# Last block's layer-3 operand: the high/low float32r split shared between the Scalar and Vector engines, with a semaphore for the Scalar share

A Trainium2 kernel in raw Bass, reviewed for correctness before it was run.

## The reference

~~~python
import numpy as np
import jax
import jax.numpy as jnp
def _softmax(x, axis=-1):
    return jax.nn.softmax(x, axis=axis)
def _gelu(x):
    return jax.nn.gelu(x, approximate=True)
def _silu(x):
    return jax.nn.silu(x)
def _sigmoid(x):
    return jax.nn.sigmoid(x)
def _layernorm(x, axis=-1, eps=1e-05):
    m = jnp.mean(x, axis=axis, keepdims=True)
    v = jnp.var(x, axis=axis, keepdims=True)
    return (x - m) / jnp.sqrt(v + eps)
def _scatter_add(tgt, idx, src, axis=0):
    return tgt.at[idx].add(src)
def _segment_sum(src, seg, n):
    return jax.ops.segment_sum(src, seg, n)
kernel_name = 'mk_gnn_resnorm_d2_gnn_r32_81ebd7'
def setup_inputs(seed: int=0):
    np.random.seed(seed)
    _w = jnp.asarray
    def _rec_inputs():
        import jax
        import jax.numpy as jnp
        _gk = jax.random.key(seed)
        x = -0.0002117 + 1 * jax.random.normal(jax.random.fold_in(_gk, 1), (3125, 256), jnp.float32)
        _s = jax.random.randint(jax.random.fold_in(_gk, 2), (25000,), 0, 3125, jnp.int32)
        _d = jax.random.randint(jax.random.fold_in(_gk, 3), (25000,), 0, 3125, jnp.int32)
        _loop = jnp.arange(3125, dtype=jnp.int32)
        src = jnp.concatenate([_s, _d, _loop])
        dst = jnp.concatenate([_d, _s, _loop])
        _o = jnp.argsort(dst, stable=True)
        src = src[_o]
        dst = dst[_o]
        edge_attr_64 = 0.000279952 + 1.00013 * jax.random.normal(jax.random.fold_in(_gk, 12), (53125, 64), jnp.float32)
        edge_weight = jax.random.uniform(jax.random.fold_in(_gk, 14), (53125,), jnp.float32, 0.0, 0.03125)
        return (x, src, dst, edge_attr_64, edge_weight)
    x, src, dst, edge_attr_64, edge_weight = _rec_inputs()
    def _L0_gnn_setup():
        import jax, jax.numpy as jnp
        import numpy as np
        N_NODES = 3125
        N_EDGES = 100000
        DIM = 256
        LEAKY_SLOPE = 0.2
        EPS = 1e-12
        key = jax.random.key(seed)
        ks = jax.random.split(key, 8)
        embeddings = jax.random.normal(ks[0], (N_NODES, DIM), dtype=jnp.float32)
        edge_src = jax.random.randint(ks[1], (N_EDGES,), 0, N_NODES, dtype=jnp.int32)
        edge_dst = jax.random.randint(ks[2], (N_EDGES,), 0, N_NODES, dtype=jnp.int32)
        edge_val = jax.random.uniform(ks[3], (N_EDGES,), dtype=jnp.float32) / 32.0
        scale = 1.0 / np.sqrt(DIM)
        W1 = jax.random.normal(ks[4], (DIM, DIM), dtype=jnp.float32) * scale
        b1 = jax.random.normal(ks[5], (DIM,), dtype=jnp.float32) * 0.01
        W2 = jax.random.normal(ks[6], (DIM, DIM), dtype=jnp.float32) * scale
        b2 = jax.random.normal(ks[7], (DIM,), dtype=jnp.float32) * 0.01
        return {'embeddings': embeddings, 'edge_src': edge_src, 'edge_dst': edge_dst, 'edge_val': edge_val, 'W1': W1, 'b1': b1, 'W2': W2, 'b2': b2}
    _L0_gnn_all = _L0_gnn_setup()
    _L0_gnn_in = {k: v for k, v in _L0_gnn_all.items() if k in ('W1', 'b1', 'W2', 'b2')}
    del _L0_gnn_all
    def _L1_gnn_setup():
        import jax, jax.numpy as jnp
        import numpy as np
        N = 3125
        E = 10000
        CIN = 256
        EDIM = 64
        EEMB = 256
        H = 1024
        LN_EPS = 1e-05
        def _ln(x, g, b):
            m = jnp.mean(x, axis=-1, keepdims=True)
            v = jnp.var(x, axis=-1, keepdims=True)
            return (x - m) * jax.lax.rsqrt(v + LN_EPS) * g + b
        key = jax.random.key(seed)
        ks = jax.random.split(key, 16)
        def w(k, i, o):
            return (jax.random.normal(k, (i, o), jnp.float32) / np.sqrt(i)).astype(jnp.float32)
        return {'x': jax.random.normal(ks[0], (N, CIN), jnp.float32), 'edge_index': jax.random.randint(ks[1], (2, E), 0, N, dtype=jnp.int64), 'edge_attr': jax.random.normal(ks[2], (E, EDIM), jnp.float32), 'eps': jnp.float32(0.0), 'ee_w1': w(ks[3], EDIM, EEMB), 'ee_b1': jnp.zeros((EEMB,), jnp.float32), 'ee_w2': w(ks[4], EEMB, CIN), 'ee_b2': jnp.zeros((CIN,), jnp.float32), 'w1': w(ks[5], CIN, H), 'b1': jnp.zeros((H,), jnp.float32), 'g1': jnp.ones((H,), jnp.float32), 'be1': jnp.zeros((H,), jnp.float32), 'w2': w(ks[6], H, H), 'b2': jnp.zeros((H,), jnp.float32), 'g2': jnp.ones((H,), jnp.float32), 'be2': jnp.zeros((H,), jnp.float32), 'w3': w(ks[7], H, CIN), 'b3': jnp.zeros((CIN,), jnp.float32), 'bn_g': jnp.ones((CIN,), jnp.float32), 'bn_b': jnp.zeros((CIN,), jnp.float32)}
    _L1_gnn_all = _L1_gnn_setup()
    _L1_gnn_in = {k: v for k, v in _L1_gnn_all.items() if k in ('eps', 'ee_w1', 'ee_b1', 'ee_w2', 'ee_b2', 'w1', 'b1', 'g1', 'be1', 'w2', 'b2', 'g2', 'be2', 'w3', 'b3', 'bn_g', 'bn_b')}
    del _L1_gnn_all
    return {'x': x, 'src': src, 'dst': dst, 'edge_attr_64': edge_attr_64, 'edge_weight': edge_weight, 'L0_gnn_W1': _L0_gnn_in['W1'], 'L0_gnn_b1': _L0_gnn_in['b1'], 'L0_gnn_W2': _L0_gnn_in['W2'], 'L0_gnn_b2': _L0_gnn_in['b2'], 'L1_gnn_eps': _L1_gnn_in['eps'], 'L1_gnn_ee_w1': _L1_gnn_in['ee_w1'], 'L1_gnn_ee_b1': _L1_gnn_in['ee_b1'], 'L1_gnn_ee_w2': _L1_gnn_in['ee_w2'], 'L1_gnn_ee_b2': _L1_gnn_in['ee_b2'], 'L1_gnn_w1': _L1_gnn_in['w1'], 'L1_gnn_b1': _L1_gnn_in['b1'], 'L1_gnn_g1': _L1_gnn_in['g1'], 'L1_gnn_be1': _L1_gnn_in['be1'], 'L1_gnn_w2': _L1_gnn_in['w2'], 'L1_gnn_b2': _L1_gnn_in['b2'], 'L1_gnn_g2': _L1_gnn_in['g2'], 'L1_gnn_be2': _L1_gnn_in['be2'], 'L1_gnn_w3': _L1_gnn_in['w3'], 'L1_gnn_b3': _L1_gnn_in['b3'], 'L1_gnn_bn_g': _L1_gnn_in['bn_g'], 'L1_gnn_bn_b': _L1_gnn_in['bn_b']}
def reference(x, src, dst, edge_attr_64, edge_weight, L0_gnn_W1, L0_gnn_b1, L0_gnn_W2, L0_gnn_b2, L1_gnn_eps, L1_gnn_ee_w1, L1_gnn_ee_b1, L1_gnn_ee_w2, L1_gnn_ee_b2, L1_gnn_w1, L1_gnn_b1, L1_gnn_g1, L1_gnn_be1, L1_gnn_w2, L1_gnn_b2, L1_gnn_g2, L1_gnn_be2, L1_gnn_w3, L1_gnn_b3, L1_gnn_bn_g, L1_gnn_bn_b):
    import jax
    import jax.numpy as jnp
    def _L0_gnn_ref(embeddings, edge_src, edge_dst, edge_val, W1, b1, W2, b2):
        import jax, jax.numpy as jnp
        import numpy as np
        N_NODES = 3125
        N_EDGES = 100000
        DIM = 256
        LEAKY_SLOPE = 0.2
        EPS = 1e-12
        ego_emb = embeddings @ W1.T + b1
        messages = edge_val[:, None] * embeddings[edge_src]
        neighbor_emb = jax.ops.segment_sum(messages, edge_dst, num_segments=embeddings.shape[0])
        interaction_emb = neighbor_emb * embeddings
        side_emb = (neighbor_emb + interaction_emb) @ W2.T + b2
        out = ego_emb + side_emb
        out = jnp.where(out >= 0, out, LEAKY_SLOPE * out)
        norm = jnp.sqrt(jnp.sum(out * out, axis=1, keepdims=True))
        return out / jnp.maximum(norm, EPS)
    def _L1_gnn_ref(x, edge_index, edge_attr, eps, ee_w1, ee_b1, ee_w2, ee_b2, w1, b1, g1, be1, w2, b2, g2, be2, w3, b3, bn_g, bn_b):
        import jax, jax.numpy as jnp
        import numpy as np
        N = 3125
        E = 10000
        CIN = 256
        EDIM = 64
        EEMB = 256
        H = 1024
        LN_EPS = 1e-05
        def _ln(x, g, b):
            m = jnp.mean(x, axis=-1, keepdims=True)
            v = jnp.var(x, axis=-1, keepdims=True)
            return (x - m) * jax.lax.rsqrt(v + LN_EPS) * g + b
        n = x.shape[0]
        sl = jnp.arange(n, dtype=edge_index.dtype)
        ei = jnp.concatenate([edge_index, jnp.stack([sl, sl], axis=0)], axis=1)
        ea = jnp.concatenate([edge_attr, jnp.zeros((n, edge_attr.shape[1]), edge_attr.dtype)], axis=0)
        src, dst = (ei[0], ei[1])
        e = jax.nn.relu(ea @ ee_w1 + ee_b1) @ ee_w2 + ee_b2
        msg = x[src] + e
        agg = jax.ops.segment_sum(msg, dst, num_segments=n)
        h = (1.0 + eps) * x + agg
        h = jax.nn.relu(_ln(h @ w1 + b1, g1, be1))
        h = jax.nn.relu(_ln(h @ w2 + b2, g2, be2))
        y = h @ w3 + b3
        out = x + y
        out = _ln(out, bn_g, bn_b)
        return jax.nn.relu(out)
    edge_index = jnp.stack([src, dst])
    x = _layernorm(x + _L0_gnn_ref(x, src, dst, edge_weight, L0_gnn_W1, L0_gnn_b1, L0_gnn_W2, L0_gnn_b2), axis=-1)
    x = _layernorm(x + _L1_gnn_ref(x, edge_index, edge_attr_64, L1_gnn_eps, L1_gnn_ee_w1, L1_gnn_ee_b1, L1_gnn_ee_w2, L1_gnn_ee_b2, L1_gnn_w1, L1_gnn_b1, L1_gnn_g1, L1_gnn_be1, L1_gnn_w2, L1_gnn_b2, L1_gnn_g2, L1_gnn_be2, L1_gnn_w3, L1_gnn_b3, L1_gnn_bn_g, L1_gnn_bn_b), axis=-1)
    return x
_drawn_inputs = setup_inputs
def setup_inputs(seed=0):
    import zlib
    import numpy as np
    out = dict(_drawn_inputs(seed))
    spreads = {'L1_gnn_ee_b1': (0.0, 0.281),
     'L1_gnn_ee_b2': (0.0, 0.1),
     'L1_gnn_b1': (0.0, 2.0),
     'L1_gnn_g1': (1.0, 0.2),
     'L1_gnn_be1': (0.0, 0.332),
     'L1_gnn_b2': (0.0, 0.1),
     'L1_gnn_g2': (1.0, 0.2),
     'L1_gnn_be2': (0.0, 0.301),
     'L1_gnn_b3': (0.0, 0.1),
     'L1_gnn_bn_g': (1.0, 0.2),
     'L1_gnn_bn_b': (0.0, 0.1)}
    factors = {'edge_weight': 8.0,
     'L0_gnn_b1': 64.0,
     'L0_gnn_W2': 8.0,
     'L0_gnn_b2': 64.0,
     'L0_gnn_W1': 5.928}
    for name, (base, spread) in spreads.items():
        noise = np.random.default_rng([zlib.crc32(name.encode()), seed]).standard_normal(out[name].shape)
        drawn = base * np.exp(spread * noise) if base else spread * noise
        out[name] = jnp.asarray(drawn.astype(out[name].dtype))
    for name, factor in factors.items():
        out[name] = (out[name] * factor).astype(out[name].dtype)
    return out
~~~

## The kernel before

This version passed the check below.

Parts that the change does not touch are left out, as marked.

~~~python
from contextlib import ExitStack
import concourse.bass as bass
from concourse import mybir
F32 = mybir.dt.float32
F32R = mybir.dt.float32r
I32 = mybir.dt.int32
ALU = mybir.AluOpType
ACT = mybir.ActivationFunctionType
AX_X = mybir.AxisListType.X
N, E, D, ED, H = 3125, 53125, 256, 64, 1024
P = 128
BLOCKS = -(-N // P)
TILES = E // N
LAST_ROWS = N - (BLOCKS - 1) * P
LAST_TILES = -(-E // P) - (BLOCKS - 1) * TILES
ROWS_PADDED = BLOCKS * P
EDGES_PADDED = BLOCKS * TILES * P
EDGES = [1, 4]
PAIRS = [(0, 2), (2, 2), (4, 2), (6, 2), (8, 2), (10, 2), (12, 2), (14, 2), (16, 1)]
NP = len(PAIRS)
LAST_PAIRS = LAST_TILES // 2
ABSENT = (BLOCKS - 2) * P
ZERO_ROW = ROWS_PADDED
assert LAST_TILES % 2 == 0
LEAD = 3
AHEAD = 4
ENDING = 3
CHUNKS = [(0, 6), (6, 6), (12, 5)]
KD = D // 128
KH = H // 128
ROWS, LOW = 33, 32
LN_EPS = 1e-5
NORM_EPS = 1e-12
SLOPE = 0.2
SUMS = 10
# ... lines 36 to 66 left out
OH_SLOTS = TILES + 2 * EDGES[-1]
OH_GROUPS = [(0, 0), (1, 1), (2, 3), (4, 5), (6, 8), (9, 9)]
# ... lines 69 to 113 left out
def gnn_program(nc, x, xT, src, dst, weight, attrT, w1T, w2T, bias01, bias02, eps_in, ee_w1, ee_b1row, ee_b1,
                ee_w2, ee_b2, m_w1, m_b1, m_g1, m_be1, m_w2, m_b2, m_g2, m_be2, m_w3, m_b3, bn_g, bn_b,
                ident_in, out):
    x1_dram = nc.dram_tensor("x1_dram", (ROWS_PADDED, D), F32).ap()
    hbase_dram = nc.dram_tensor("hbase_dram", (ROWS_PADDED, D), F32).ap()
    table_dram = nc.dram_tensor("table_dram", (ROWS_PADDED + 1, 2 * D), F32).ap()
    with ExitStack() as keep:
        def sb(name, shape, dt, ctx=keep):
            return ctx.enter_context(nc.sbuf_tensor(name, shape, dt))
        def psum(name, shape, ctx):
            return ctx.enter_context(nc.psum_tensor(name, shape, F32))
        def sem(name, ctx=keep):
            return ctx.enter_context(nc.semaphore(name))
# ... lines 127 to 139 left out
        with ExitStack() as ca:
# ... lines 141 to 234 left out
            DD = 11
            DA = 5
            X_READ, TABLE_MADE, HB_MADE = 4, 10, 11
            N_CONST = 16 * 14
# ... lines 239 to 258 left out
        with ExitStack() as cb:
            def s2(name, shape, dt):
                return sb(name, shape, dt, cb)
            def m2(name):
                return sem(name)
            def place(address):
# ... lines 265 to 269 left out
            w1_low = s2("w1_low", [128, KD, H], F32R)
            w2_low = s2("w2_low", [128, KH, H], F32R)
            w3_low = s2("w3_low", [128, KH, D], F32R)
            w1_high = s2("w1_high", [128, KD, H], F32R)
            a1 = s2("a1", [128, 2, KH, P], F32R)
            ident_r = s2("ident_r", [P, P], F32R)
            place(raw_base + 8 * 4 * D)
            bias = s2("bias", [P, 2 * H + D], F32)
            w3_high = s2("w3_high", [128, KH, D], F32R)
            a2 = s2("a2", [128, 2, KH, P], F32R)
            aF = [s2(f"aF{n}", [128, KH, P], F32) for n in range(2)]
            zn = s2("zn", [P, H], F32)
            hT = s2("hT", [128, 2, KD * P], F32R)
            counts = hT[:, 1, :]
            bng, bnb = s2("bng", [P, D], F32), s2("bnb", [P, D], F32)
            place(msg_base + 8 * 16 * D)
            w2_high = s2("w2_high", [128, KH, H], F32R)
            source_oh = w2_high[:, 3:5, :].rearrange("p a (j n) -> p (a j) n", n=2 * P)
            place(msg_base + 16 * 16 * D)
            assert nc.sbuf_base + LAST_TILES * 8 * D <= early_end
            grow = s2("grow", [P, TILES, 2 * D], F32R)
            zero2 = s2("zero2", [P, P], F32)
            zrow = s2("zrow", [P, D], F32)
            hbx = s2("hbx", [P, D], F32)
            x1f = s2("x1f", [P, D], F32)
            h = s2("h", [P, D], F32)
            t = s2("t", [P, D], F32)
            v = s2("v", [P, D], F32)
            g1, be1 = s2("g1", [128, KH], F32), s2("be1", [128, KH], F32)
            g2, be2 = s2("g2", [128, KH], F32), s2("be2", [128, KH], F32)
            idx2 = [s2(f"idx2_{c}", [P, m], I32) for c, (_, m) in enumerate(CHUNKS)]
            bs = [s2(f"bs{n}", [P, 2, 6], F32) for n in range(2)]
            mv = [s2(f"mv{n}", [P, 8], F32) for n in range(2)]
            fs = s2("fs", [P, 6], F32)
            fm = s2("fm", [P, 8], F32)
            assert nc.sbuf_base <= stores_base
            ps_s = psum("ps_s", [P, 512], cb)
            ps_z = [psum(f"ps_z{n}", [P, 2, 512], cb) for n in range(2)]
            ps_tr = psum("ps_tr", [128, 2, 512], cb)
            ps_y = psum("ps_y", [P, 512], cb)
            consts2 = m2("consts2")
            bias_in = [m2(f"bias_in{layer}") for layer in range(3)]
            w_high, w_copied, w_ready = m2("w_high"), m2("w_copied"), m2("w_ready")
            prep2 = m2("prep2")
            z_open = [[m2(f"z_open{n}_{half}") for half in range(2)] for n in range(2)]
            y_open = m2("y_open")
            banks_written = m2("banks_written")
            rebased = m2("rebased")
            split_high = [m2(f"split_high{n}") for n in range(2)]
            idx2_ready = [m2(f"idx2_ready{c}") for c in range(3)]
            got = [m2(f"got{j}") for j in range(TILES)]
            hb_in, x1_in, x1_last_in = m2("hb_in"), m2("x1_in"), m2("x1_last_in")
            oh2_ready = m2("oh2_ready")
            sum_done = m2("sum_done")
            h_half, h_ready = m2("h_half"), m2("h_ready")
            h_turned = m2("h_turned")
            hT_high, hT_ready = m2("hT_high"), m2("hT_ready")
            z_done = [m2(f"z_done{n}") for n in range(2)]
            ln = [m2(f"ln{n}") for n in range(2)]
            std = [m2(f"std{n}") for n in range(2)]
            zn_ready = [[m2(f"zn_ready{n}_{half}") for half in range(2)] for n in range(2)]
            turned2 = [m2(f"turned2_{n}") for n in range(2)]
            relu_out = [m2(f"relu_out{n}") for n in range(2)]
            a_ready = [m2(f"a_ready{n}") for n in range(2)]
            y_done = m2("y_done")
            fin = m2("fin")
            fstd = m2("fstd")
            out_stored = m2("out_stored")
            FIRST_Z, LATE_Z = 5, 6
            AHEAD_GROUPS = 3
            SPLIT_SUM = 3
            LATE = 1
            LATE_SUM = 6
            LAST_SUM = SUMS - 1
            LN = 5
            FIN = 11
            X1_READ = 7
            pieces = [(w1_raw[:, k, :], w1_high[:, k, :], w1_low[:, k, :]) for k in range(KD)]
            pieces += [(w2_raw[:, k, :], w2_high[:, k, :], w2_low[:, k, :]) for k in range(KH)]
            pieces += [tuple(w[:, k:k + KH // 2, :] for w in (w3_raw, w3_high, w3_low)) for k in (0, KH // 2)]
            N_SPLIT = len(pieces)
            HALVES = 2 * N_SPLIT
            LAYER_1, LAYER_2 = 2 * KD, 2 * (KD + KH)
            assert HALVES == LAYER_2 + 4
            def flat(part, half):
                if len(part.shape) == 3:
                    part = part.rearrange("p a b -> p (a b)")
                return part[:, half * 512:(half + 1) * 512]
            LAST = BLOCKS - 1
            def half_bank(m):
                if m < 2:
                    return ps_z[0][:, m, :]
                if m < 14:
                    return (ps_z[1][:, 0, :], ps_z[1][:, 1, :], ps_y[:, :], ps_tr[:, 1, :])[(m - 2) % 4]
                return (ps_y[:, :], ps_z[0][:, 0, :], ps_z[0][:, 1, :])[(m - 14) % 3]
            def half_bank_free(m):
                if m < 6:
# ... lines 367 to 370 left out
            def a_of(layer, p):
                if isinstance(p, int) and (layer, p) in ((0, LAST), (1, LAST - 1)):
                    return (a2, a1)[layer]
                return (a1, a2)[layer]
            def z_of(layer, p):
                return ps_z[0] if layer == 1 and isinstance(p, int) and p == LAST else ps_z[layer]
# ... lines 377 to 716 left out
        def _(pe):
# ... lines 718 to 737 left out
            def near_step(path, b, c, bank):
# ... lines 739 to 743 left out
                if 2 <= c <= NP - 1:
                    pe.wait_ge(message, NP * b + c + 1)
                elif c == 1:
                    pe.wait_ge(message, NP * b + 2)
                elif c == SUMS - 1:
                    pe.wait_ge(message, NP * (b + 1) + (path.edge + 1) // 2)
                for j in range(j0, j0 + m):
# ... lines 751 to 759 left out
            def products(b, part):
                k = part % KD
                if part < KD:
# ... lines 763 to 769 left out
                    pe.matmul(ps_d[:, 0:D], xTb[:, k, :], w1T_sb[:, k, :], start=False, stop=False)
                elif part < 2 * KD:
                    if k == 0:
                        pe.wait_ge(sT_ready, b + 1)
# ... lines 774 to 777 left out
                else:
                    if k == 0 and edge_bank(b) is ps_w:
                        after(pe, dd_of, b - 1, HB_MADE)
                    elif k == 0:
                        pe.wait_ge(message, NP * (BLOCKS - 1) + b - (BLOCKS - 3) + 1)
                    if k == 0:
# ... lines 784 to 856 left out
            def second_stage():
# ... lines 858 to 892 left out
                def first_step(path, c):
# ... lines 894 to 901 left out
                    if c == 1:
                        mm.then_inc(sum_done, 2)
                    elif c > 1:
                        mm.then_inc(sum_done, 1)
                    else:
# ... lines 907 to 918 left out
                def turn_h(path, b):
                    pe.wait_ge(h_ready, b + 1)
                    wait(pe, relu_out[0 if path.skewed else 1], 2 * b)
                    for k in range(KD):
                        mm = pe.transpose(ps_tr[:, 0, k * P:(k + 1) * P], h[:, k * 128:(k + 1) * 128], ident[:, :])
# ... lines 924 to 929 left out
                def layer1(b, n):
# ... lines 931 to 934 left out
                    for k in range(KD):
                        mm = three(ps_z[0][:, n, :], [hT[:, a, k * P:(k + 1) * P] for a in range(2)],
                                   [w[:, k, cols] for w in (w1_high, w1_low)], k == KD - 1)
                    mm.then_inc(z_done[0], 1)
                def layer2(b, n, first=0, end=KH):
                    if first == 0:
# ... lines 941 to 947 left out
                    if end == KH:
                        mm.then_inc(z_done[1], 1)
                def layer2_with(b, n, w):
                    cols = slice(n * 512, (n + 1) * 512)
# ... lines 952 to 959 left out
                    else:
                        for k in range(KH):
                            mm = pe.matmul(ps_z[1][:, n, :], a1[:, 0, k, :], w[:, k, cols], start=False,
                                           stop=k == KH - 1, skip_group_check=True)
                        mm.then_inc(z_done[1], 1)
                def layer3(b, half):
                    if half == 0:
# ... lines 967 to 973 left out
                def turn_z(path, layer, b, half, free=None):
                    if free:
                        pe.wait_ge(relu_out[free[0]], 2 * free[1] + half + 1)
                    elif layer == 0:
                        pe.wait_ge(hT_ready, b + 1)
                        wait(pe, relu_out[1], 2 * (b - 1) + half + 1)
                    else:
                        pe.wait_ge(relu_out[0], 2 * b + half + 1)
                        if path.skewed and exists(b + 1):
                            pe.wait_ge(hT_ready, b + 2)
# ... lines 984 to 1063 left out
                def last_blocks(path):
# ... lines 1065 to 1082 left out
                    pe.wait_ge(y_open, BLOCKS)
                    for quarter in range(4):
                        pe.wait_ge(a_ready[1], 2 * LAST + quarter + 1)
                        for k in range(2 * quarter, 2 * quarter + 2):
                            mm = three(ps_y[:, 0:D], [a2[:, a, k, :] for a in range(2)],
                                       [w[:, k, :] for w in (w3_high, w3_low)], k == KH - 1)
                    mm.then_inc(y_done, 1)
# ... lines 1090 to 1140 left out
        def _(act):
# ... lines 1142 to 1146 left out
            def weight_highs(first, end):
                for whole, high_part, _ in pieces[first:end]:
                    act.activation(high_part, whole, ACT.Copy).then_inc(w_high, 1)
            def highs(path, q, n, k):
                j0, m = PAIRS[k]
                wait(act, summed, path.slot_free(q, k))
                for j in range(j0, j0 + m):
                    act.wait_ge(gathered[j], 16 * (q + (2 if path is General else 1)))
                    act.activation(msg[:, j, 0, 0:D], raw[:, j, :], ACT.Copy,
                                   scale=w_sb[:, tile_cols(n, j)])
                act.wait_ge(edge_net, NP * q + k + 1)
# ... lines 1158 to 1160 left out
            def turned(b):
                act.wait_ge(s_turned, b + 1)
                wait(act, edge_dense, b)
                act.activation(sT[:, :], ps_t[:, 0:4 * P], ACT.Copy).then_inc(sT_ready, 1)
            def leak(b):
                act.wait_ge(dense, b + 1)
                after(act, dd_of, b - 1, 1)
                act.activation(ol[:, :], ps_d[:, 0:D], ACT.Copy, scale=SLOPE).then_inc(da_of(b)[0], 1)
            def norm(b):
                made, at = da_of(b)
# ... lines 1171 to 1177 left out
            def table_high(b, par):
                after(act, dd_of, b, 9)
                act.activation(table[par][:, 0, :], tb[:, :], ACT.Copy).then_inc(da_of(b)[0], 1)
            def near_block(path, b, par):
                for s in range(NP):
# ... lines 1183 to 1195 left out
            def near_program(path):
# ... lines 1197 to 1221 left out
                act.wait_ge(counted, 1)
                act.activation(counts, ps_sum[1][:, 0:2 * P], ACT.Copy).then_inc(counts_copied, 1)
                weight_highs(2, 6)
            def general_program():
# ... lines 1226 to 1237 left out
            def second_stage():
# ... lines 1239 to 1243 left out
                def open_z(layer, b, n):
                    wait(act, zn_ready[layer][n], b)
                    at = layer * H + n * 512
                    act.activation(ps_z[layer][:, n, :], bias[:, at:at + 512], ACT.Copy)\
                       .then_inc(z_open[layer][n], 1)
                def open_y(b):
                    wait(act, fin, FIN * (b - 1) + 1)
                    act.activation(ps_y[:, 0:D], bias[:, 2 * H:2 * H + D], ACT.Copy).then_inc(y_open, 1)
                def h_high(b):
                    act.wait_ge(h_turned, b + 1)
                    wait(act, z_done[0], 2 * b)
                    act.activation(hT[:, 0, :], ps_tr[:, 0, 0:KD * P], ACT.Copy).then_inc(hT_high, 1)
                def deviation(layer, b):
                    act.wait_ge(ln[layer], LN * b + 3)
                    act.activation(mv[layer][:, 2:3], mv[layer][:, 1:2], ACT.Sqrt, bias=ln_eps[:, :])\
                       .then_inc(std[layer], 1)
                def normalize(layer, b, free=None):
                    act.wait_ge(ln[layer], LN * (b + 1))
                    if free:
                        act.wait_ge(turned2[free[0]], 2 * (free[1] + 1))
                    elif layer == 0:
                        wait(act, turned2[1], 2 * b)
                    else:
# ... lines 1267 to 1269 left out
                def relu(layer, b, half):
# ... lines 1271 to 1274 left out
                    for c in range(4):
                        k = 4 * half + c
                        ins = act.activation(aF[layer][:, k, :], ps_tr[:, half, c * P:(c + 1) * P], ACT.Relu,
                                             bias=bb[:, k:k + 1], scale=gg[:, k:k + 1])
                    ins.then_inc(relu_out[layer], 1)
                def finish_std(b, n):
                    act.wait_ge(fin, FIN * b + (3, 9)[n])
# ... lines 1282 to 1288 left out
                    if exists(i):
                        h_high(i)
                    if exists(i - 2):
                        finish_std(i - 2, 1)
                    if exists(i - 1):
                        deviation(1, i - 1)
                        normalize(1, i - 1)
                        if exists(i):
                            open_z(1, i, 0)
                        relu(1, i - 1, 0)
                    if exists(i):
                        deviation(0, i)
                        normalize(0, i)
                    if exists(i - 1):
                        relu(1, i - 1, 1)
                    if exists(i):
                        relu(0, i, 0)
                        relu(0, i, 1)
                        if exists(i - 1):
                            open_z(1, i, 1)
                        if exists(i + 1):
                            open_z(0, i + 1, 0)
                            open_z(0, i + 1, 1)
                def late_iteration(i):
                    if i == 1:
                        act.wait_ge(bias_in[2], 16)
                    h_high(i)
                    deviation(1, i - 1)
                    normalize(1, i - 1)
                    open_z(1, i, 0)
                    relu(1, i - 1, 0)
                    deviation(0, i)
                    normalize(0, i)
                    relu(1, i - 1, 1)
                    open_y(i - 1)
                    if exists(i - 2):
                        finish_std(i - 2, 0)
                    relu(0, i, 0)
                    relu(0, i, 1)
                    open_z(1, i, 1)
                    open_z(0, i + 1, 0)
                    open_z(0, i + 1, 1)
                    if exists(i - 2):
                        finish_std(i - 2, 1)
                def last_relu():
                    def high_quarter(quarter):
                        ks = slice(2 * quarter, 2 * quarter + 2)
                        act.wait_ge(relu_out[1], 2 * LAST + quarter + 1)
                        act.activation(a2[:, 0, ks, :], aF[1][:, ks, :], ACT.Copy).then_inc(split_high[1], 1)
                    act.wait_ge(z_done[1], 2 * BLOCKS)
                    for k in range(KH):
                        if k % 4 == 0:
                            act.wait_ge(turned2[1], 2 * LAST + k // 4 + 1)
                        ins = act.activation(aF[1][:, k, :], ps_tr[:, k // 4, (k % 4) * P:(k % 4 + 1) * P], ACT.Relu,
                                             bias=be2[:, k:k + 1], scale=g2[:, k:k + 1])
                        if k % 2 == 1:
                            ins.then_inc(relu_out[1], 1)
                        elif k > 0:
                            high_quarter(k // 2 - 1)
                        if k == 4:
                            finish_std(LAST - 1, 0)
                    high_quarter(3)
                def open_last(n):
                    act.wait_ge(zn_ready[0][n], BLOCKS)
                    at = H + n * 512
                    act.activation(z_of(1, LAST)[:, n, :], bias[:, at:at + 512], ACT.Copy).then_inc(z_open[1][n], 1)
                def last_blocks():
                    h_high(LAST)
                    open_y(LAST - 1)
                    finish_std(LAST - 2, 0)
                    finish_std(LAST - 2, 1)
                    deviation(0, LAST)
                    normalize(0, LAST, (1, LAST - 2))
                    open_last(0)
                    relu(0, LAST, 0)
                    relu(0, LAST, 1)
                    open_last(1)
                    deviation(1, LAST - 1)
                    normalize(1, LAST - 1, (0, LAST))
                    relu(1, LAST - 1, 0)
                    relu(1, LAST - 1, 1)
                    deviation(1, LAST)
                    normalize(1, LAST, (1, LAST - 1))
                    open_y(LAST)
                    last_relu()
                    finish_std(LAST - 1, 1)
                    finish_std(LAST, 0)
                    finish_std(LAST, 1)
                def first_block():
                    act.wait_ge(bias_in[0], 16)
                    act.wait_ge(w_ready, 2)
                    open_z(0, 0, 0)
                    open_z(0, 0, 1)
                    weight_highs(6, 8)
                    h_high(0)
                    weight_highs(8, N_SPLIT)
                    act.wait_ge(w_ready, 12)
                    act.wait_ge(bias_in[1], 16)
                    open_z(1, 0, 0)
                    open_z(1, 0, 1)
                    act.wait_ge(consts2, 96)
                    deviation(0, 0)
                    normalize(0, 0)
                    relu(0, 0, 0)
                    relu(0, 0, 1)
                    act.wait_ge(w_ready, HALVES)
                    open_z(0, 1, 0)
                    open_z(0, 1, 1)
                def near_program(path):
                    first_block()
# ... lines 1399 to 1435 left out
        def _(dve):
# ... lines 1437 to 1519 left out
            def tail(b, n, par, lag=1):
                made, at = dd_of(b)
                act_made, act_at = da_of(b)
                if n == 1:
                    dve.wait_ge(dense, b + 1)
                    dve.wait_ge(act_made, act_at + 1)
                    ins = dve.tensor_tensor(o[:, :], ps_d[:, 0:D], ol[:, :], ALU.max)
                elif n == 2:
                    dve.wait_ge(act_made, act_at + 3)
                    ins = dve.tensor_scalar(st[:, 2:3], st[:, 1:2], NORM_EPS, None, ALU.max)
                elif n == 3:
                    dve.wait_ge(made, at + 2)
                    ins = dve.reciprocal(st[:, 3:4], st[:, 2:3])
                elif n == X_READ:
                    dve.wait_ge(made, at + 3)
                    dve.wait_ge(xr_in, 16 * (b + 1))
                    ins = dve.scalar_tensor_tensor(y[:, :], o[:, :], st[:, 3:4], xr[:, :], ALU.mult, ALU.add)
                elif n == 5:
                    dve.wait_ge(made, at + 4)
                    ins = dve.bn_stats(bn6[:, :], y[:, :])
                elif n == 6:
                    dve.wait_ge(made, at + 5)
                    dve.nop(nofuse=True)
                    ins = dve.bn_aggr(st[:, 3:5], bn6[:, :])
                elif n == 7:
                    dve.wait_ge(act_made, act_at + 4)
                    ins = dve.reciprocal(st[:, 6:7], st[:, 5:6])
                elif n == 8:
                    dve.wait_ge(made, at + 7)
                    wait(dve, x1_stored, 16 * (b - lag))
                    wait(dve, table_stored, 16 * (b - lag))
                    ins = dve.tensor_scalar(x1[par][:, :], y[:, :], st[:, 3:4], st[:, 6:7], ALU.subtract, ALU.mult)
                elif n == 9:
                    dve.wait_ge(made, at + 8)
                    ins = dve.tensor_tensor(tb[:, :], x1[par][:, :], eb2[:, :], ALU.add)
                elif n == TABLE_MADE:
                    dve.wait_ge(act_made, act_at + DA)
                    ins = dve.tensor_tensor(table[par][:, 1, :], tb[:, :], table[par][:, 0, :].bitcast(F32),
# ... lines 1558 to 1673 left out
            def second_stage():
# ... lines 1675 to 1707 left out
                    dve.tensor_tensor(h[:, :], ps_s[:, 0:D], hbx[:, :], ALU.add).then_inc(h_half, 1)
                    dve.wait_ge(h_half, loaded)
                    dve.tensor_tensor(h[:, :], ps_s[:, D:2 * D], h[:, :], ALU.add).then_inc(h_ready, 1)
                def h_low(b):
                    dve.wait_ge(hT_high, b + 1)
                    dve.tensor_tensor(hT[:, 1, :], ps_tr[:, 0, 0:KD * P], hT[:, 0, :].bitcast(F32), ALU.subtract)\
                       .then_inc(hT_ready, 1)
                def stats(layer, b, n):
                    dve.wait_ge(z_done[layer], 2 * b + n + 1)
                    dve.bn_stats(bs[layer][:, n, :], z_of(layer, b)[:, n, :]).then_inc(ln[layer], 1)
                def aggregate(out_, in_, s, value):
                    dve.wait_ge(s, value)
                    dve.nop(nofuse=True)
                    dve.bn_aggr(out_, in_).then_inc(s, 1)
                def norm_scalars(layer, b):
                    m = mv[layer]
                    dve.wait_ge(std[layer], b + 1)
                    dve.reciprocal(m[:, 3:4], m[:, 2:3]).then_inc(ln[layer], 1)
                    dve.wait_ge(ln[layer], LN * b + 4)
                    dve.scalar_tensor_tensor(m[:, 4:5], m[:, 0:1], -1.0, m[:, 3:4], ALU.mult, ALU.mult)\
                       .then_inc(ln[layer], 1)
                def normalize(layer, b, free=None):
                    if free:
                        dve.wait_ge(turned2[free[0]], 2 * (free[1] + 1))
                    elif layer == 0:
                        wait(dve, turned2[1], 2 * b)
                    else:
                        dve.wait_ge(turned2[0], 2 * (b + 1))
                    m = mv[layer]
                    dve.tensor_scalar(zn[:, 512:H], z_of(layer, b)[:, 1, :], m[:, 0:1], m[:, 3:4], ALU.subtract,
                                      ALU.mult).then_inc(zn_ready[layer][1], 1)
                def split(layer, b, half):
                    a = a_of(layer, b)
                    if a is not (a1, a2)[layer]:
                        if layer == 0:
                            dve.wait_ge(y_done, LAST - 1)
                        else:
                            dve.wait_ge(z_done[1], 2 * LAST)
                    elif layer == 0:
                        wait(dve, z_done[1], 2 * b)
                    else:
                        wait(dve, y_done, b)
                    ks = slice(4 * half, 4 * half + 4)
                    dve.wait_ge(relu_out[layer], 2 * b + half + 1)
                    dve.tensor_copy(a[:, 0, ks, :], aF[layer][:, ks, :]).then_inc(split_high[layer], 1)
                    dve.wait_ge(split_high[layer], 2 * b + half + 1)
                    dve.tensor_tensor(a[:, 1, ks, :], aF[layer][:, ks, :], a[:, 0, ks, :].bitcast(F32), ALU.subtract)\
                       .then_inc(a_ready[layer], 1)
                def last_low(quarter):
                    ks = slice(2 * quarter, 2 * quarter + 2)
                    dve.wait_ge(split_high[1], 2 * LAST + quarter + 1)
                    dve.tensor_tensor(a2[:, 1, ks, :], aF[1][:, ks, :], a2[:, 0, ks, :].bitcast(F32), ALU.subtract)\
                       .then_inc(a_ready[1], 1)
                def step(b, n, ins):
                    ins.then_inc(fin, 1)
                    dve.wait_ge(fin, FIN * b + n)
                def x1_of(b):
                    return hbx if isinstance(b, int) and b == LAST else x1f
                def finish1(b):
                    dve.wait_ge(y_done, b + 1)
                    if x1_of(b) is hbx:
                        dve.wait_ge(x1_last_in, 16)
                    else:
                        dve.wait_ge(x1_in, 16 * (b + 1))
                    step(b, 1, dve.tensor_tensor(t[:, :], ps_y[:, 0:D], x1_of(b)[:, :], ALU.add))
                    step(b, 2, dve.bn_stats(fs[:, :], t[:, :]))
                    aggregate(fm[:, 0:2], fs[:, :], fin, FIN * b + 2)
                    dve.wait_ge(fin, FIN * b + 3)
                    dve.scalar_tensor_tensor(t[:, :], t[:, :], fm[:, 0:1], bng[:, :], ALU.subtract, ALU.mult)\
                       .then_inc(fin, 1)
                def finish2(b, first=5, end=10):
                    if first == 5:
                        dve.wait_ge(fstd, 2 * b + 1)
                        step(b, 5, dve.reciprocal(fm[:, 6:7], fm[:, 2:3]))
                        step(b, 6, dve.scalar_tensor_tensor(v[:, :], t[:, :], fm[:, 6:7], bnb[:, :], ALU.mult,
                                                            ALU.add))
                    if end == 10:
                        step(b, 7, dve.scalar_tensor_tensor(v[:, :], v[:, :], 0.0, x1_of(b)[:, :], ALU.max, ALU.add))
                        step(b, 8, dve.bn_stats(fs[:, :], v[:, :]))
                        aggregate(fm[:, 4:6], fs[:, :], fin, FIN * b + 8)
                def finish3(b):
                    dve.wait_ge(fstd, 2 * b + 2)
                    step(b, 10, dve.reciprocal(fm[:, 7:8], fm[:, 3:4]))
                    wait(dve, out_stored, 16 * b)
                    dve.tensor_scalar(res[:, :], v[:, :], fm[:, 4:5], fm[:, 7:8], ALU.subtract, ALU.mult)\
                       .then_inc(fin, 1)
                def iteration(path, i):
                    if exists(i - 2):
                        finish1(i - 2)
                    if exists(i + 1) and exists(i):
                        for group in range(AHEAD_GROUPS, len(OH_GROUPS)):
                            near_oh(path, i + 1, group)
                    if exists(i):
                        h_low(i)
                    if exists(i - 2):
                        finish2(i - 2)
                    if exists(i - 1):
                        stats(1, i - 1, 0)
                    if exists(i - 2):
# ... lines 1807 to 1835 left out
                    stats(1, i - 1, 0)
                    stats(1, i - 1, 1)
                    scalars(1, i - 1)
                    normalize(1, i - 1)
                    if exists(i - 2):
                        finish1(i - 2)
                    stats(0, i, 0)
                    stats(0, i, 1)
                    scalars(0, i)
                    normalize(0, i)
                    for group in range(4, len(OH_GROUPS)):
                        near_oh(path, i + 1, group)
                    split(1, i - 1, 0)
                    split(1, i - 1, 1)
                    split(0, i, 0)
                    split(0, i, 1)
                    if exists(i - 2):
                        finish2(i - 2)
                        finish3(i - 2)
                    take_h(i + 1, SUMS * (i + 2), i + 1)
                    for group in range(AHEAD_GROUPS):
                        near_oh(path, i + 2, group)
                def scalars(layer, b):
                    aggregate(mv[layer][:, 0:2], bs[layer][:, :, :], ln[layer], LN * b + 2)
                    norm_scalars(layer, b)
                def last_blocks():
                    finish1(LAST - 2)
                    h_low(LAST)
                    finish2(LAST - 2)
                    stats(1, LAST - 1, 0)
                    finish3(LAST - 2)
                    stats(0, LAST, 0)
                    stats(0, LAST, 1)
                    scalars(0, LAST)
                    normalize(0, LAST, (1, LAST - 2))
                    split(0, LAST, 0)
                    stats(1, LAST - 1, 1)
                    aggregate(mv[1][:, 0:2], bs[1][:, :, :], ln[1], LN * (LAST - 1) + 2)
                    split(0, LAST, 1)
                    norm_scalars(1, LAST - 1)
                    normalize(1, LAST - 1, (0, LAST))
                    stats(1, LAST, 0)
                    split(1, LAST - 1, 0)
                    split(1, LAST - 1, 1)
                    stats(1, LAST, 1)
                    scalars(1, LAST)
                    normalize(1, LAST, (1, LAST - 1))
                    finish1(LAST - 1)
                    last_low(0)
                    last_low(1)
                    finish2(LAST - 1, 5, 7)
                    last_low(2)
                    finish2(LAST - 1, 7, 10)
                    last_low(3)
                    finish3(LAST - 1)
                    finish1(LAST)
                    finish2(LAST)
                    finish3(LAST)
                def first_block(path):
                    weight_lows_from_copies(0, 8)
                    take_h(0, SUMS, 0)
                    weight_lows_from_copies(8, 10)
                    h_low(0)
                    weight_lows_from_copies(10, 13)
                    stats(0, 0, 0)
                    weight_lows_from_copies(13, 14)
                    stats(0, 0, 1)
                    scalars(0, 0)
                    normalize(0, 0)
                    near_oh(path, 1, 0)
                    near_oh(path, 1, 1)
                    weight_lows_from_copies(14, 15)
                    split(0, 0, 0)
                    split(0, 0, 1)
                    weight_lows_from_copies(15, LAYER_2)
                    for group in range(2, len(OH_GROUPS)):
                        near_oh(path, 1, group)
                    weight_lows_from_copies(LAYER_2, HALVES)
                    dve.wait_ge(consts2, 96)
                    take_h(1, 2 * SUMS, 1)
                def near_program(path):
                    first_block(path)
                    for i in range(1, LATE + 1):
                        late_iteration(path, i)
                    with dve.Fori(LATE + 1, BLOCKS - 2) as i:
                        iteration(path, i)
                    iteration(path, LAST - 1)
                    last_blocks()
                def general_program():
                    enter()
                    weight_lows(0, N_SPLIT)
                    dve.wait_ge(consts2, 96)
                    dve.tensor_scalar(dst_f[:, :, :], dst_f[:, :, :], float(ROWS_PADDED), None, ALU.add).then_inc(rebased, 1)
                    dve.wait_ge(rebased, 1)
                    def general_block(b):
                        with dve.Fori(0, BLOCKS) as n:
                            q = b * BLOCKS + n
                            for k, (j0, m) in enumerate(PAIRS):
                                dve.wait_ge(sum_done, NP * q + k + 1)
                                equal(dve, oh[:, j0:j0 + m, :], lane[:, P:2 * P], dst2[:, tile_cols(n, j0, m)], m)\
                                    .then_inc(oh2_ready, 1)
                        dve.wait_ge(oh2_ready, NP * BLOCKS * (b + 1))
# ... lines 1938 to 1996 left out
def kernel(**inputs):
# ... lines 1998 to 2001 left out
    for name, a in build_arrays(inputs).items():
        arrays[f"in_{name}"] = a
        args.append(nc.dram_tensor(f"in_{name}", a.shape, mybir.dt.from_np(a.dtype), kind="ExternalInput").ap())
    args.append(nc.dram_tensor("out", (N, D), F32, kind="ExternalOutput").ap())
# ... lines 2006 to 2008 left out
~~~

## The change

The final block's second-layer activations must be split into a float32r high part and a residual low part, a quarter at a time, before the last layer-3 matmuls. The Scalar engine made all four high parts, those of quarters 0 to 2 between its Relu steps, which delayed the Relus. The change gives the high parts of quarters 0 and 1 to the Vector engine (`last_split`) and keeps quarters 2 and 3 on the Scalar engine. Those two are counted on a new semaphore, `last_high`, so the Relus run with less interruption and the matmuls can start sooner.

~~~diff
--- before.py
+++ after.py
@@ -314,8 +314,9 @@
             z_open = [[m2(f"z_open{n}_{half}") for half in range(2)] for n in range(2)]
             y_open = m2("y_open")
             banks_written = m2("banks_written")
             rebased = m2("rebased")
+            last_high = m2("last_high")
             split_high = [m2(f"split_high{n}") for n in range(2)]
             idx2_ready = [m2(f"idx2_ready{c}") for c in range(3)]
             got = [m2(f"got{j}") for j in range(TILES)]
             hb_in, x1_in, x1_last_in = m2("hb_in"), m2("x1_in"), m2("x1_last_in")
@@ -1333,21 +1334,20 @@
                 def last_relu():
                     def high_quarter(quarter):
                         ks = slice(2 * quarter, 2 * quarter + 2)
                         act.wait_ge(relu_out[1], 2 * LAST + quarter + 1)
-                        act.activation(a2[:, 0, ks, :], aF[1][:, ks, :], ACT.Copy).then_inc(split_high[1], 1)
+                        act.activation(a2[:, 0, ks, :], aF[1][:, ks, :], ACT.Copy).then_inc(last_high, 1)
                     act.wait_ge(z_done[1], 2 * BLOCKS)
                     for k in range(KH):
                         if k % 4 == 0:
                             act.wait_ge(turned2[1], 2 * LAST + k // 4 + 1)
                         ins = act.activation(aF[1][:, k, :], ps_tr[:, k // 4, (k % 4) * P:(k % 4 + 1) * P], ACT.Relu,
                                              bias=be2[:, k:k + 1], scale=g2[:, k:k + 1])
                         if k % 2 == 1:
                             ins.then_inc(relu_out[1], 1)
-                        elif k > 0:
-                            high_quarter(k // 2 - 1)
-                        if k == 4:
+                        if k == 5:
                             finish_std(LAST - 1, 0)
+                            high_quarter(2)
                     high_quarter(3)
                 def open_last(n):
                     act.wait_ge(zn_ready[0][n], BLOCKS)
                     at = H + n * 512
@@ -1752,11 +1752,17 @@
                     dve.tensor_copy(a[:, 0, ks, :], aF[layer][:, ks, :]).then_inc(split_high[layer], 1)
                     dve.wait_ge(split_high[layer], 2 * b + half + 1)
                     dve.tensor_tensor(a[:, 1, ks, :], aF[layer][:, ks, :], a[:, 0, ks, :].bitcast(F32), ALU.subtract)\
                        .then_inc(a_ready[layer], 1)
-                def last_low(quarter):
+                def last_split(quarter):
                     ks = slice(2 * quarter, 2 * quarter + 2)
-                    dve.wait_ge(split_high[1], 2 * LAST + quarter + 1)
+                    if quarter < 2:
+                        dve.wait_ge(z_done[1], 2 * BLOCKS)
+                        dve.wait_ge(relu_out[1], 2 * LAST + quarter + 1)
+                        dve.tensor_copy(a2[:, 0, ks, :], aF[1][:, ks, :]).then_inc(split_high[1], 1)
+                        dve.wait_ge(split_high[1], 2 * LAST + quarter + 1)
+                    else:
+                        dve.wait_ge(last_high, quarter - 1)
                     dve.tensor_tensor(a2[:, 1, ks, :], aF[1][:, ks, :], a2[:, 0, ks, :].bitcast(F32), ALU.subtract)\
                        .then_inc(a_ready[1], 1)
                 def step(b, n, ins):
                     ins.then_inc(fin, 1)
@@ -1880,14 +1886,14 @@
                     stats(1, LAST, 1)
                     scalars(1, LAST)
                     normalize(1, LAST, (1, LAST - 1))
                     finish1(LAST - 1)
-                    last_low(0)
-                    last_low(1)
+                    last_split(0)
+                    last_split(1)
                     finish2(LAST - 1, 5, 7)
-                    last_low(2)
+                    last_split(2)
                     finish2(LAST - 1, 7, 10)
-                    last_low(3)
+                    last_split(3)
                     finish3(LAST - 1)
                     finish1(LAST)
                     finish2(LAST)
                     finish3(LAST)
~~~

## The check

The check is the build for the chip, then a run in the instruction-level simulator with its race detector on. The run must end, and the outputs must be finite and agree with the reference within bounds. The ways it can end:

A. it passes
B. a data race: two accesses to the same memory (SBUF, PSUM or DRAM) that nothing orders, a PSUM bank conflict among them
C. a semaphore race: a wait that different increments can meet, or an increment or clear that is not ordered with a wait and can change what the wait sees
D. deadlock or hang: instructions wait on each other for ever, whether the build finds the cycle, the simulator stops, or the run times out
E. NaN or inf turns up in an output or on the way
F. wrong values: finite, but they differ from the reference by more than the check allows
G. a read of memory that was never written or still holds another tile's data, or an access out of bounds
H. the build refuses the kernel: no space, an operand or instruction that the hardware rules do not allow, or a check of the builder such as low-precision accumulation
I. the chip stops the program with an error

## The review, before the run

`BLOCKS` is 25 and `LAST` is 24, so `2 * LAST` is 48 and `2 * BLOCKS` is 50.

**Buffer `a2`, high and low parts.** `a_of(0, LAST)` is also `a2`, so layer 2 of block 24 reads it before layer 3's operand overwrites it. The new Vector copy is a new writer here, so this is the first danger. It is guarded by `dve.wait_ge(z_done[1], 2 * BLOCKS)`, the count after both layer-2 halves of block 24. The Vector engine had already met 50 in `stats(1, LAST, 1)`. The Scalar copies stay behind `act.wait_ge(z_done[1], 2 * BLOCKS)`. The Vector subtractions of quarters 2 and 3 follow quarter 0's wait in program order. Block 23's layer 3 uses `a1`, so it does not meet these writes.

**Buffer `aF[1]`, Relu output.** `relu_out[1]` stands at 48 after 24 blocks of two increments. Odd `k` then gives 49, 50, 51 and 52.
- Quarters 0 and 1 on the Vector engine wait for 49 and 50. These cover `k` 0–1 and 2–3, exactly the slices `ks` reads.
- On the Scalar engine `high_quarter(2)` runs after the increment at `k == 5` and waits for 51. `high_quarter(3)` runs after the loop and waits for 52. Neither waits for an increment that comes later in its own stream.
- An increment on the second Relu of a pair covers the first by engine order, as the four-instruction `relu` already assumes.
- Later Relus write other `k` slices than those being read.
- Relu overwriting block 23's data is ordered as before: `turned2[1]` follows `normalize(1, LAST, ...)`, which comes after `split(1, LAST - 1, 1)` on the Vector engine.

**Semaphore `split_high[1]`.** `split` leaves it at 48, and the two copies raise it to 49 and 50. `dve.wait_ge(split_high[1], 2 * LAST + quarter + 1)` asks for those values. All its increments are now on one engine. The wait between copy and subtract is required: the Trainium skill's "VectorE: DVE Perf Modes" says consecutive Vector instructions do not make a read-after-write safe.

**Semaphore `last_high`.** The Scalar engine increments it twice, for quarters 2 and 3. The Vector engine waits for `quarter - 1`, which is 1 and then 2. Each Scalar copy itself follows the wait on its Relus, so this one semaphore also orders the Vector read of `aF[1]`.

**Semaphore `a_ready[1]`.** There is still one increment per quarter, in order, reaching 52. TensorE waits for `2 * LAST + quarter + 1`. Each increment is on the subtraction, which has itself waited for the high part, so both parts have landed.

**Deadlock.** Moving `finish_std(LAST - 1, 0)` to `k == 5` is the place that deserves the least trust.
- It waits for `fin` at 11·23+3 = 256. `finish1(LAST - 1)` produces that before `last_split(0)`, and it needs only layer 3 of block 23 and the x1 load.
- The Vector engine in `last_split(0)` and `last_split(1)` needs only Relus 0–3, which come before the moved call.
- `finish2(LAST - 1, 5, 7)` needs `fstd` at 47, from that call. `last_split(2)` needs the copy right after it.
- `finish2(LAST - 1, 7, 10)` needs nothing new from the Scalar engine. `last_split(3)` needs `high_quarter(3)`.
- `finish_std(LAST - 1, 1)` comes only after `last_relu`, and waits for `fin` 262, which the Vector engine reaches before `last_split(3)`.
- `open_y(LAST)` needs the first step of `finish1(LAST - 1)`, which precedes every new wait.

No cycle closes.

**Build and numerics.** `tensor_copy` from float32 to float32r in SBUF is the form that `split` uses. The shapes are `[128, 2, 128]` on both sides and all operands start at partition 0. The low part is still the exact remainder against the stored high part. No SBUF or PSUM allocation changes. One semaphore is added: the second stage now has 68, against the 256 on the core, of which some are reserved. The first stage's list is not shown, but its visible names do not suggest a count near the limit.

**Not visible.** A hidden call to `last_low`, or a hidden wait for `split_high[1]` above 50, would break. Every visible user was updated, and the general path runs register-indexed blocks, for which this block-24 tail is not written.

Chances: A 94%, B 1.5%, C 1%, D 1.5%, E 0.2%, F 0.6%, G 0.2%, H 0.8%, I 0.2%.

Forecast: A

## The result

The version passed the check. It also gave the right result on a Trainium2 chip.

## An earlier try

An earlier version of this change failed with a semaphore race:

~~~text
SemaphoreRace: Activation (I-19943) increments semaphore 184:split_high1 from 50 to 51 and is not ordered after DVE (I-26041)'s wait for it >= 49, which can be met by DVE (I-26039) (incremented it to 49) and also by this update: on hardware the wait may pass after either.
~~~

From that version to this one:

~~~diff
--- before.py
+++ after.py
@@ -309,18 +309,19 @@
             ps_y = psum("ps_y", [P, 512], cb)
             consts2 = m2("consts2")
             bias_in = [m2(f"bias_in{layer}") for layer in range(3)]
             w_high, w_copied, w_ready = m2("w_high"), m2("w_copied"), m2("w_ready")
             prep2 = m2("prep2")
             z_open = [[m2(f"z_open{n}_{half}") for half in range(2)] for n in range(2)]
             y_open = m2("y_open")
             banks_written = m2("banks_written")
             rebased = m2("rebased")
+            last_high = m2("last_high")
             split_high = [m2(f"split_high{n}") for n in range(2)]
             idx2_ready = [m2(f"idx2_ready{c}") for c in range(3)]
             got = [m2(f"got{j}") for j in range(TILES)]
             hb_in, x1_in, x1_last_in = m2("hb_in"), m2("x1_in"), m2("x1_last_in")
             oh2_ready = m2("oh2_ready")
             sum_done = m2("sum_done")
             h_half, h_ready = m2("h_half"), m2("h_ready")
             h_turned = m2("h_turned")
             hT_high, hT_ready = m2("hT_high"), m2("hT_ready")
@@ -1328,19 +1329,19 @@
                     open_z(1, i, 1)
                     open_z(0, i + 1, 0)
                     open_z(0, i + 1, 1)
                     if exists(i - 2):
                         finish_std(i - 2, 1)
                 def last_relu():
                     def high_quarter(quarter):
                         ks = slice(2 * quarter, 2 * quarter + 2)
                         act.wait_ge(relu_out[1], 2 * LAST + quarter + 1)
-                        act.activation(a2[:, 0, ks, :], aF[1][:, ks, :], ACT.Copy).then_inc(split_high[1], 1)
+                        act.activation(a2[:, 0, ks, :], aF[1][:, ks, :], ACT.Copy).then_inc(last_high, 1)
                     act.wait_ge(z_done[1], 2 * BLOCKS)
                     for k in range(KH):
                         if k % 4 == 0:
                             act.wait_ge(turned2[1], 2 * LAST + k // 4 + 1)
                         ins = act.activation(aF[1][:, k, :], ps_tr[:, k // 4, (k % 4) * P:(k % 4 + 1) * P], ACT.Relu,
                                              bias=be2[:, k:k + 1], scale=g2[:, k:k + 1])
                         if k % 2 == 1:
                             ins.then_inc(relu_out[1], 1)
                         if k == 5:
@@ -1752,19 +1753,21 @@
                     dve.wait_ge(split_high[layer], 2 * b + half + 1)
                     dve.tensor_tensor(a[:, 1, ks, :], aF[layer][:, ks, :], a[:, 0, ks, :].bitcast(F32), ALU.subtract)\
                        .then_inc(a_ready[layer], 1)
                 def last_split(quarter):
                     ks = slice(2 * quarter, 2 * quarter + 2)
                     if quarter < 2:
                         dve.wait_ge(z_done[1], 2 * BLOCKS)
                         dve.wait_ge(relu_out[1], 2 * LAST + quarter + 1)
                         dve.tensor_copy(a2[:, 0, ks, :], aF[1][:, ks, :]).then_inc(split_high[1], 1)
-                    dve.wait_ge(split_high[1], 2 * LAST + quarter + 1)
+                        dve.wait_ge(split_high[1], 2 * LAST + quarter + 1)
+                    else:
+                        dve.wait_ge(last_high, quarter - 1)
                     dve.tensor_tensor(a2[:, 1, ks, :], aF[1][:, ks, :], a2[:, 0, ks, :].bitcast(F32), ALU.subtract)\
                        .then_inc(a_ready[1], 1)
                 def step(b, n, ins):
                     ins.then_inc(fin, 1)
                     dve.wait_ge(fin, FIN * b + n)
                 def x1_of(b):
                     return hbx if isinstance(b, int) and b == LAST else x1f
                 def finish1(b):
                     dve.wait_ge(y_done, b + 1)
~~~

## Which parts matter

Each of these was run through the same check:

- the change without its part at lines 1337 to 1337 (from `act.activation(a2[:, 0, ks, :], aF[1][:, ks, :], ACT.Copy).then_inc(sp`) of the kernel before: failed with a semaphore race ("SemaphoreRace: Activation (I-19943) increments semaphore 185:split_high1 from 50 to 51 and is not ordered after DVE (I-26041)'s wait for it >= 49, which can be met by DVE (I-26039) (incremented it to 49) and also by this update: on hardware the wait may pass after either.")

## Why

The riskiest place is the semaphore that tells the Vector engine a high part has landed. Its count stands at 48 when the tail begins, because `split` increments `split_high[1]` twice for each of 24 blocks. In the passing version the tail raises it only from `last_split`. The copies of quarters 0 and 1 make it 49 and 50, and each is met by `dve.wait_ge(split_high[1], 2 * LAST + quarter + 1)`. All these increments and waits are on one engine, so 49 can only mean that quarter 0's copy is done.

The Scalar copies of quarters 2 and 3 count on `last_high`, which nothing else visible increments. `dve.wait_ge(last_high, quarter - 1)` asks for 1 and then 2, in the order the Scalar engine makes them.

The earlier try shows what a small slip does. There the Scalar copies still incremented `split_high[1]`. The Scalar copy of quarter 2 waits for `relu_out[1]` at 51, which its own engine raises. Before it comes `finish_std(LAST - 1, 0)`, which waits for `fin` at 256, made by `finish1(LAST - 1)` before `last_split(0)` starts.

Neither wait depends on the Vector engine having passed its wait for 49. The detector said so: the update "is not ordered after DVE (I-26041)'s wait for it >= 49". In the simulated order the Scalar update went from 50 to 51. On hardware it could come first and make 49 itself. The Vector engine could then subtract before its own copy had landed, against whatever `a2` held. That wrong value was not run.

The left-out run confirms the necessary line. With `.then_inc(split_high[1], 1)` kept in `high_quarter`, the same race came back, on semaphore 185 instead of 184. In that variant nothing visible increments `last_high`, so the later Vector waits would also have nothing to meet them. The race was what the run reported, so that hang is not shown.

Sharing a semaphore between engines is not in itself the fault. The version before did so: the Vector engine raised it to 48 and the Scalar engine then took it to 52. That was ordered. In the Scalar `last_blocks`, `normalize(1, LAST, (1, LAST - 1))` waits for `ln[1]` at 125. The Vector engine reaches that count only after `split(1, LAST - 1, 1)` and its wait for 48.

The data have their own order. `a2` is last read as layer 2's operand by the matmuls counted in `z_done[1]`, and both engines wait for 50 before they write it. In `last_split` this wait repeats one already made in `stats(1, LAST, 1)`, so dropping it should change nothing; that is not run. The `aF[1]` slices are ordered by `relu_out[1]`, at 49 and 50 for the Vector copies and 51 and 52 for the Scalar copies. TensorE's `a_ready[1]` still rises once per quarter from the subtraction.

The moved `finish_std(LAST - 1, 0)` closes no cycle. On the Scalar engine it follows Relus 0 to 5. On the Vector engine its producer `finish1(LAST - 1)` stands before `last_split(0)`, and its consumer `finish2(LAST - 1, 5, 7)` stands after `last_split(1)`, which needs only Relus 0 to 3. The pass shows that this order ends.

The evidence does not say whether the change is faster, and no run separates the moved call from the rest.

## On a chip

This version also gave the right result on a Trainium2 chip, as the result states. In general a right run on a chip shows one timing only, whereas the race message says that "on hardware the wait may pass after either".

## The review in hindsight

The forecast was right. The step that decided it is "All its increments are now on one engine.", together with the paragraph that counts `last_high` as 1 and 2. Both tool messages turn on exactly this point.

The review named the moved `finish_std` as the place deserving least trust, yet both failing runs failed on the choice of semaphore in `high_quarter`, and no run tests the moved call by itself. It stated that the increments share an engine without saying what two engines would cost: a Scalar increment could meet the Vector wait for 49.

Its remark that the semaphore count seems far from the limit was loose. The left-out run numbers `split_high1` as 185, and 50 semaphores are declared after it. If they are numbered in a row, the last is about 235 of 256. The build accepted this.

## What to carry to other kernels

When work that one engine did is divided between two, do not let both raise the same semaphore where a new increment could come before one that an earlier wait counts and meet that wait in its place, whichever engine makes that wait. For every wait, list all increments that could reach its value, and follow the other engine's own waits to see whether its increment could come first. If it could, give that engine its own semaphore, count it from zero, change producer and consumer together, and check the order of the data accesses again.
